# A change to a kernel

A Trainium2 kernel in raw Bass. Each change is traced through the code before it is run; then its result is given, and at the end why.

## The inputs

From the reference program:

~~~python
kernel_name = 'mk_seq_preln_d2_jaxref_r8_31c526'
~~~

The reference program's inputs, by name, type and shape:

~~~text
L0_attn_x: float32 [2, 1024, 128]
L0_attn_Wq: float32 [128, 128]
L0_attn_bq: float32 [128]
L0_attn_Wk: float32 [128, 128]
L0_attn_bk: float32 [128]
L0_attn_Wv: float32 [128, 128]
L0_attn_bv: float32 [128]
L0_attn_Wo: float32 [128, 128]
L0_attn_bo: float32 [128]
L0_ffn_w_gate: float32 [352, 128]
L0_ffn_w_up: float32 [352, 128]
L0_ffn_w_down: float32 [128, 352]
L1_attn_log_A: float32 [128, 32]
L1_attn_B_w: float32 [32, 128]
L1_attn_B_b: float32 [32]
L1_attn_C_w: float32 [32, 128]
L1_attn_C_b: float32 [32]
L1_attn_D_skip: float32 [128]
L1_attn_dt_w: float32 [128, 128]
L1_attn_dt_b: float32 [128]
L1_ffn_gate_w: float32 [128, 8]
L1_ffn_w1: float32 [8, 128, 512]
L1_ffn_b1: float32 [8, 512]
L1_ffn_w2: float32 [8, 512, 128]
L1_ffn_b2: float32 [8, 128]
~~~

## The kernel

This version passes the check below. Parts that the changes do not touch are left out, as marked.

~~~python
from contextlib import ExitStack
import numpy as np
import concourse.bass as bass
from concourse import mybir
F32 = mybir.dt.float32
BF16 = mybir.dt.bfloat16
F32R = mybir.dt.float32r
I32 = mybir.dt.int32
ALU = mybir.AluOpType
ACT = mybir.ActivationFunctionType
AX = mybir.AxisListType
P = 128
# ... lines 13 to 17 left out
BANK = 512
# ... lines 19 to 21 left out
HD = D // HEADS
QUAD = 4
PASSES = BATCH * HEADS // QUAD
QC = QUAD * HD
KT = SEQ // P
PARTS = 3
PROD = PARTS * PARTS * HD
ROWS = 96
ATT_SCALE = 1.0 / float(np.sqrt(np.float32(HD)))
VW = 16
STEPS = 2 * KT
MAX_TILES = 2
PASS_TILES = QUAD * KT
LEAD = 22
SETS = 3
BELOW = float(np.nextafter(np.float32(1.0), np.float32(0.0)))
EXP_BITS = 0x7F800000
HALF_BIT = 0x00400000
PAIRS = TILES // 2
FFN = 352
PEEL = 12
RING = 4
QB = 16
NSTATE = 32
ROUNDS = NSTATE // RING
TURNED_FROM = 3
EXPERTS = 8
HIDDEN = 512
HT = HIDDEN // P
UNITS = 2 * CHUNKS
WF = 6 * D + FFN
QMAX = 4 * FFN
def build_kernel(nc, i, out):
    ctx = ExitStack()
    def sb(name, shape, dt=F32):
        return ctx.enter_context(nc.sbuf_tensor(name, shape, dt))
    def sem(name):
        return ctx.enter_context(nc.semaphore(name))
    with ctx:
        ps = ctx.enter_context(nc.psum_tensor("ps", [P, 8, BANK], F32))
        x = sb("x", [P, TILES, D])
        xc = sb("xc", [P, TILES, D])
        sq = sb("sq", [P, TILES, D])
        xt = sb("xt", [P, TOKENS])
        ident = sb("ident", [P, P])
        stat = sb("stat", [P, 4, TILES])
        zero = sb("zero", [P, 2])
        none_b = sb("none_b", [P, 2], BF16)
        expo = sb("expo", [P, TILES])
        wf = sb("wf", [P, WF])
        wfq = sb("wfq", [P, WF])
        wgu_t = sb("wgu_t", [P, 2, FFN])
        wd_t = sb("wd_t", [P, 3, D])
        wdt = sb("wdt", [P, D])
        wbc = sb("wbc", [P, 2, D])
        cols = sb("cols", [P, 4])
        log_a = sb("log_a", [P, NSTATE])
        sel = sb("sel", [P, NSTATE])
        sel_b = sb("sel_b", [P, NSTATE], BF16)
        wgate = sb("wgate", [P, EXPERTS])
        b1r = sb("b1r", [EXPERTS * HT, P])
        b2 = sb("b2", [EXPERTS, D])
        tri = sb("tri", [P, EXPERTS, EXPERTS])
        ssm_t = sb("ssm_t", [P, 3, D])
        b1t = sb("b1t", [P, (EXPERTS + 2) * HT])
        b1_now = sb("b1_now", [P, 2, HT])
        phase = ExitStack()
        def sb(name, shape, dt=F32):
            return phase.enter_context(nc.sbuf_tensor(name, shape, dt))
        w4 = sb("w4", [P, 4, D])
        perm = sb("perm", [P, 2, P])
        cos = sb("cos", [P, SEQ])
        sin = sb("sin", [P, SEQ])
# ... lines 95 to 105 stand in the diff
        bqk = sb("bqk", [P, 2])
        bperm = sb("bperm", [P, 2, 2])
        bv_all = sb("bv_all", [P, D])
        bo_all = sb("bo_all", [P, D])
        nmax = sb("nmax", [P, 2, 16])
        nmax_k = sb("nmax_k", [P, 2, 2, QUAD, 4])
        nmax_p = sb("nmax_p", [P, 32], BF16)
        nmax_t = sb("nmax_t", [P, 2, 32], BF16)
        o_sb = sb("o_sb", [P, 2, BANK])
        den = sb("den", [P, BATCH, HEADS * SEQ // P])
        rden = sq[:].rearrange("p (b t) c -> p b (t c)", b=BATCH)
        num = sb("num", [P, TOKENS])
        phase.close()
        fx = sb("fx", [P, 2, QMAX])
        fe = sb("fe", [P, 2, QMAX])
        fblk = sb("fblk", [P, 2, 3, QMAX // QB])
        hid = sb("hid", [P, 2, QMAX])
        hid_q = sb("hid_q", [P, 2, QMAX])
        hid_t = sb("hid_t", [P, 3, BANK])
        gu = sb("gu", [P, 2, 2, QMAX])
        phase.close()
        cbr = sb("cbr", [P, RING, SEQ])
        abar = sb("abar", [P, RING, SEQ])
        hst = sb("hst", [P, RING, SEQ])
        hc = sb("hc", [P, RING, SEQ])
        dtx = sb("dtx", [P, TOKENS])
        ln_u = sb("ln_u", [P, SEQ])
        a_neg = sb("a_neg", [P, NSTATE])
        dt = sb("dt", [P, TOKENS])
        zt = sb("zt", [P, TOKENS])
        bc32 = sb("bc32", [P, 2, TOKENS])
        bcp = sb("bcp", [P, TOKENS], BF16)
        dtb = sb("dtb", [P, 2, KT, D])
        dtxt = sb("dtxt", [P, BATCH, KT, D])
        bt = sb("bt", [P, BATCH, KT, NSTATE])
        phase.close()
        w12 = [t[:, 0:2 * HIDDEN].rearrange("p (m c) -> p m c", c=HIDDEN) for t in (wf, wfq)]
        w12_h = sb("w12_h", [P, 2, 2, HIDDEN], F32R)
        w12_l = sb("w12_l", [P, 2, 2, HIDDEN], F32R)
        xh = sb("xh", [P, TOKENS], F32R)
        xl = sb("xl", [P, TOKENS], F32R)
        act_t = sb("act_t", [P, 2, HT, BANK])
        act_h = sb("act_h", [P, 2, HT, BANK], F32R)
        act_l = sb("act_l", [P, 2, HT, BANK], F32R)
        gate = sb("gate", [P, 2, TOKENS])
        term = sb("term", [P, BANK])
        acc = sb("acc", [P, TOKENS])
        lg = sb("lg", [P, TILES, EXPERTS])
        gt = sb("gt", [P, TILES, EXPERTS, EXPERTS])
        eq = sb("eq", [P, TILES, EXPERTS, EXPERTS])
        rank = sb("rank", [P, TILES, EXPERTS])
        is01 = sb("is01", [P, 2, TILES, EXPERTS])
        top = sb("top", [P, 6, TILES])
        comb = sb("comb", [P, TILES, EXPERTS])
        comb_t = sb("comb_t", [EXPERTS, TOKENS])
        phase.close()
        q_dram = nc.dram_tensor("q_dram", (PASSES, 2, PARTS, QC, BANK), BF16, kind="Internal").ap()
        k_dram = nc.dram_tensor("k_dram", (PASSES, 2, PARTS, QC, BANK), BF16, kind="Internal").ap()
        o_dram = nc.dram_tensor("o_dram", (PASSES, P, SEQ), F32, kind="Internal").ap()
        c_dram = nc.dram_tensor("c_dram", (EXPERTS, TOKENS), F32, kind="Internal").ap()
        s_dram = nc.dram_tensor("s_dram", (BATCH, NSTATE, SEQ), F32, kind="Internal").ap()
# ... lines 167 to 176 left out
        s_v1 = sem("s_v1")
# ... lines 178 to 192 left out
        s_qk = [sem(f"s_qk{n}") for n in range(SETS)]
# ... lines 194 to 198 left out
        s_st = sem("s_st")
        s_exp = sem("s_exp")
        s_pv = sem("s_pv")
# ... lines 202 to 226 left out
        s_w34 = sem("s_w34")
        s_dtw_ps = sem("s_dtw_ps")
        s_dtw = sem("s_dtw")
        s_zps = sem("s_zps")
        s_z = sem("s_z")
        s_e = sem("s_e")
        s_u = sem("s_u")
        s_ln = sem("s_ln")
        s_dt = sem("s_dt")
        s_bp = sem("s_bp")
        s_bp2 = sem("s_bp2")
        s_bp3 = sem("s_bp3")
        s_rest3 = sem("s_rest3")
        s_bc = sem("s_bc")
        s_a = sem("s_a")
        s_abar = sem("s_abar")
        s_bb = sem("s_bb")
        s_dxt_ps = sem("s_dxt_ps")
        s_dxt = sem("s_dxt")
        s_dtb = sem("s_dtb")
        s_tdb = sem("s_tdb")
        s_c_out = [sem(f"s_c_out{n}") for n in range(BATCH)]
        s_c = [sem(f"s_c{n}") for n in range(RING)]
        s_dbx = sem("s_dbx")
        s_scan = sem("s_scan")
        s_hc = sem("s_hc")
        s_y3 = sem("s_y3")
        s_selb = sem("s_selb")
        s_lgps = sem("s_lgps")
        s_diff = sem("s_diff")
        s_ediff = sem("s_ediff")
        s_comb = sem("s_comb")
        s_combt_ps = sem("s_combt_ps")
        s_combt = sem("s_combt")
        s_b2 = sem("s_b2")
        s_l1 = sem("s_l1")
        s_gelu = sem("s_gelu")
        s_l2 = sem("s_l2")
        s_moe = sem("s_moe")
        s_acc = sem("s_acc")
        s_mstep = sem("s_mstep")
        s_xh = sem("s_xh")
        s_xl = sem("s_xl")
        s_w_h = sem("s_w_h")
        s_w_l = sem("s_w_l")
        s_act_h = sem("s_act_h")
        s_act_l = sem("s_act_l")
        s_term = sem("s_term")
        s_comb_out = sem("s_comb_out")
        s_gate = [sem(f"s_gate{n}") for n in range(2)]
        s_back = sem("s_back")
        s_final = sem("s_final")
        block = ctx.enter_context(nc.Block())
        count = {"dve": 0, "pool": 0}
        def dve_step(ins):
            count["dve"] += 1
            ins.then_inc(s_v1, 1)
            nc.vector.wait_ge(s_v1, count["dve"])
        def pool_step(ins):
            count["pool"] += 1
            ins.then_inc(s_p1, 1)
# ... lines 288 to 293 stand in the diff
            return m >= TURNED_FROM and (m % 4 != 2 if m < 12 else m % 3 != 0)
        def turned_before(m):
            return sum(turned(j) for j in range(m))
        BT_BANK = (6, 4)
        Z_BANK, B_BANK, C_BANK = (3, 3, 4, 6), (2, 2, 7, 4), (1, 1, 5, 7)
        def norm_dve_a(k, h):
            a, b = h * TILES // 2, (h + 1) * TILES // 2
            dve_step(nc.vector.tensor_reduce(stat[:, 0, a:b], x[:, a:b, :], AX.X, ALU.add))
            dve_step(nc.vector.tensor_scalar(stat[:, 1, a:b], stat[:, 0, a:b], 1.0 / D, None, ALU.mult))
            if k % 2:
                nc.vector.wait_ge(s_turned, 4 * k)
            nc.vector.tensor_tensor(xc[:, a:b, :], x[:, a:b, :], bc(stat[:, 1, a:b], D),
                                    ALU.subtract).then_inc(s_centred, 1)
        def norm_dve_var(k, h):
            a, b = h * TILES // 2, (h + 1) * TILES // 2
            nc.vector.wait_ge(s_squared, 2 * k + h + 1)
            nc.vector.tensor_reduce(stat[:, 2, a:b], sq[:, a:b, :], AX.X, ALU.add).then_inc(s_var, 1)
        def norm_dve_scale(k, h):
            a, b = h * TILES // 2, (h + 1) * TILES // 2
            u = 2 * k + h
            nc.vector.wait_ge(s_rstd, u + 1)
            nc.vector.wait_ge(s_centred, u + 1)
            nc.vector.tensor_tensor(xc[:, a:b, :], xc[:, a:b, :], bc(stat[:, 3, a:b], D),
                                    ALU.mult).then_inc(s_normed, 1)
        def norm_dve_b(k, h):
            norm_dve_var(k, h)
            norm_dve_scale(k, h)
        def norm_act(k, h):
            a, b = h * TILES // 2, (h + 1) * TILES // 2
            u = 2 * k + h
            nc.scalar.wait_ge(s_centred, u + 1)
            if k:
                nc.scalar.wait_ge(s_var, u - 1)
            if k == 2:
                nc.scalar.wait_ge(s_turned, 4 * k + 2 * (h - 1))
            nc.scalar.activation(sq[:, a:b, :], xc[:, a:b, :], ACT.Square).then_inc(s_squared, 1)
        def norm_pool(k, h):
            a, b = h * TILES // 2, (h + 1) * TILES // 2
            u = 2 * k + h
            nc.gpsimd.wait_ge(s_var, u + 1)
            if k:
                nc.gpsimd.wait_ge(s_normed, u - 1)
            pool_step(nc.gpsimd.tensor_scalar(stat[:, 3, a:b], stat[:, 2, a:b], 1.0 / D, EPS, ALU.mult, ALU.add))
            nc.gpsimd.tensor_tensor(stat[:, 3, a:b], stat[:, 3, a:b], expo[:, a:b], ALU.pow).then_inc(s_rstd, 1)
        def turn_pe(k, g, bank=None):
            bank = g if bank is None else bank
            nc.tensor.wait_ge(s_normed, 2 * k + g // 2 + 1)
            if k:
                nc.tensor.wait_ge(s_xt, 4 * (k - 1) + g + 1)
            for j in range(4):
                mm = nc.tensor.transpose(ps[:, bank, j * P:(j + 1) * P], xc[:, 4 * g + j, :], ident[:])
            mm.then_inc(s_turned, 1)
        def turn_act(k, g, bank=None):
            bank = g if bank is None else bank
            nc.scalar.wait_ge(s_turned, 4 * k + g + 1)
            if k == 2:
                nc.scalar.wait_ge(s_gu, PAIRS * (1 + g // 2))
            if k == 3:
                nc.scalar.wait_ge(s_skip, BATCH)
            nc.scalar.activation(xt[:, g * BANK:(g + 1) * BANK], ps[:, bank, :], ACT.Copy).then_inc(s_xt, 1)
        X_PIECE = (1, 4)
        HID_PIECE = (2, 3, 5, 6)
        def blocks(ap):
            return ap.rearrange("p (b k) -> p b k", k=QB)
        def x_half(t, h):
            return t[:, 8 * h:8 * h + 8, :].rearrange("p t c -> p (t c)")
        def quant(n, src, dst, ready, free=None, scaled=None, before_last=None, reduced=None):
            w = src.shape[1]
            blk = fblk[:, n % 2, :, 0:w // QB]
            q, e = fx[:, n % 2, 0:w], fe[:, n % 2, 0:w]
            nc.vector.wait_ge(*ready)
            if n >= 2:
                nc.vector.wait_ge(s_quant, n - 1)
            dve_step(nc.vector.tensor_reduce(blk[:, 0], blocks(src), AX.X, ALU.max, apply_absolute_value=True))
            dve_step(nc.vector.tensor_scalar(blk[:, 1], blk[:, 0], 1.0 / 6.0, 1e-12, ALU.mult, ALU.max))
            dve_step(nc.vector.reciprocal(blk[:, 2], blk[:, 1]))
            if reduced:
                reduced()
            dve_step(nc.vector.scalar_tensor_tensor(blocks(q), blocks(src), BELOW, bc(blk[:, 2], QB), ALU.mult, ALU.mult))
            if scaled:
                scaled()
            dve_step(nc.vector.tensor_scalar(e.bitcast(I32), q.bitcast(I32), EXP_BITS, HALF_BIT,
                                             ALU.bitwise_and, ALU.bitwise_or))
            dve_step(nc.vector.tensor_scalar(e, e, 1.5, 2.0 ** 22, ALU.max, ALU.mult))
            dve_step(nc.vector.tensor_tensor(q, q, e, ALU.add))
            dve_step(nc.vector.tensor_tensor(q, q, e, ALU.subtract))
            if before_last:
                before_last()
            if free:
                nc.vector.wait_ge(*free)
# ... lines 384 to 390 stand in the diff
            xv = i["L0_attn_x"].rearrange("b (t p) c -> p (b t) c", p=P)
            for h in range(2):
                sp.dma_start(x[:, 8 * h:8 * h + 8, :], xv[:, 8 * h:8 * h + 8, :]).then_inc(s_x[h], 16)
            sp.dma_start(ident[:], i["ident"]).then_inc(s_const, 16)
            for n, w in enumerate(("Wq", "Wk", "Wv", "Wo")):
                sp.dma_start(w4[:, n, :], i["L0_attn_" + w]).then_inc(s_const, 16)
            sp.dma_start(perm[:], i["perm"].rearrange("n p c -> p n c")).then_inc(s_const, 16)
            for n, b in enumerate(("bq", "bk")):
                sp.dma_start(bqk[:, n:n + 1], i["L0_attn_" + b].rearrange("(p o) -> p o", o=1)).then_inc(s_const, 16)
            sp.dma_start(cos[:], i["cos"]).then_inc(s_const, 16)
            sp.dma_start(sin[:], i["sin"]).then_inc(s_const, 16)
            for b, t in (("bv", bv_all), ("bo", bo_all)):
                sp.dma_start(t[:], i["L0_attn_" + b].rearrange("(o c) -> o c", o=1).to_broadcast([P, D])).then_inc(s_const, 16)
            sp.wait_ge(s_fill, 1)
            for n in range(SETS):
                for k, t in enumerate((qs[n], ks[n])):
                    sp.dma_start(t[PROD:ROWS].rearrange("n f (a h) t -> n (f a) (h t)", h=2), fill[:, k]).then_inc(s_set, 16)
            sp.wait_ge(s_wfz, 1)
            for n, w in enumerate(("gate", "up")):
                src = i["L0_ffn_w_" + w]
                sp.dma_start(wf[:, 3 * n * D:(3 * n + 2) * D].rearrange("p (t c) -> p t c", c=D),
                             src[0:2 * P].rearrange("(t p) c -> p t c", p=P)).then_inc(s_wf, 16)
                sp.dma_start(wf[0:FFN - 2 * P, (3 * n + 2) * D:(3 * n + 3) * D], src[2 * P:FFN]).then_inc(s_wf, 16)
            sp.dma_start(wf[:, 6 * D:WF], i["L0_ffn_w_down"]).then_inc(s_wf, 16)
            col = lambda name: i["L1_attn_" + name].rearrange("(p o) -> p o", o=1)
            sp.dma_start(wdt[:], i["L1_attn_dt_w"]).then_inc(s_w34, 16)
            sp.dma_start(cols[:, 0:1], col("dt_b")).then_inc(s_w34, 16)
            sp.dma_start(cols[:, 3:4], col("D_skip")).then_inc(s_w34, 16)
            for n in range(4):
                rows = slice(NSTATE * n, NSTATE * (n + 1))
                for m, w in enumerate("BC"):
                    sp.dma_start(wbc[rows, m], i[f"L1_attn_{w}_w"]).then_inc(s_w34, 16)
                    sp.dma_start(cols[rows, 1 + m:2 + m], col(w + "_b")).then_inc(s_w34, 16)
            sp.dma_start(log_a[:], i["L1_attn_log_A"]).then_inc(s_w34, 16)
            sp.dma_start(sel[:], i["sel"]).then_inc(s_w34, 16)
            sp.dma_start(wgate[:], i["L1_ffn_gate_w"]).then_inc(s_w34, 16)
            sp.dma_start(b1r[:], i["L1_ffn_b1"].rearrange("e (h p) -> (e h) p", p=P)).then_inc(s_w34, 16)
            sp.dma_start(b2[:], i["L1_ffn_b2"]).then_inc(s_w34, 16)
            sp.dma_start(tri[:], i["tri"]).then_inc(s_w34, 16)
            def store_parts(u):
                c, kind = divmod(u, 2)
                sp.wait_ge(s_part3, u + 1)
                dst = (q_dram, k_dram)[kind]
                for g in range(QUAD):
                    sp.dma_start(dst[4 * (c // 2) + g, c % 2].rearrange("n c t -> c n t"),
                                 parts[QC * g:QC * g + QC, u % CHUNKS]).then_inc(s_parts_out[u % CHUNKS], 16)
            def load_heads(it, p, f):
                for h in range(QUAD):
                    q, k = (t[bass.ds(it, 1), f].rearrange("o n (d h) t -> (o n d) h t", h=QUAD)[0:2 * HD, h]
                            for t in (q_dram, k_dram))
                    sp.dma_start(km[p][32 * h:32 * h + 32, f], k.unsqueeze(0).to_broadcast([2, 2 * HD, BANK])).then_inc(s_qm[p], 16)
                    for a in range(2):
                        sp.dma_start(qm[p][32 * h + 16 * a:32 * h + 16 * a + 16, f],
                                     q[HD * a:HD * a + HD].unsqueeze(0).to_broadcast([2, HD, BANK])).then_inc(s_qm[p], 16)
            def load(it, p):
                for f in range(2):
                    sp.dma_start(qs[p][0:PROD, f], q_dram[bass.ds(it, 1), f].rearrange(
                        "o n (d h) t -> (o n d) (h t)", h=QUAD).unsqueeze(1).to_broadcast([PARTS * HD, PARTS, QUAD * BANK])).then_inc(s_qk[p], 16)
# ... lines 449 to 455 stand in the diff
                    sp.dma_start(
                        qs[p][PROD:PROD + 2, half].rearrange("n h (q t) -> n (h q) t", t=P)[:, :, 32 * z:32 * z + 32],
                        nmax_t[32 * z:32 * z + 32, half, :]).then_inc(s_nrow[half], 16)
            def store_out(it, half):
                sp.wait_ge(s_o, 2 * it + half + 2)
                sp.dma_start(o_dram[bass.ds(it, 1), :, half * BANK:(half + 1) * BANK].rearrange("o r t -> (o r) t"),
                             o_sb[:, half, :]).then_inc(s_o_out[half], 16)
            for u in range(CHUNKS):
                store_parts(u)
            for n in range(CHUNKS):
                sp.wait_ge(s_parts_out[n], 16 * QUAD)
            sp.wait_ge(s_set, 16 * 2 * SETS)
            load(0, 0)
            load(1, 1)
            load_heads(1, 1, 0)
            store_maxima(0, 0, 0)
            load_heads(1, 1, 1)
            load(2, 2)
            def one_pass(it, p, more, again=None, meanwhile=None):
                store_maxima(it, p, 1)
                if it + 2 < PASSES:
                    for f in range(2):
                        load_heads(it + 2, (p + 2) % SETS, f)
                if it == 0:
                    for u in range(CHUNKS, 2 * CHUNKS):
                        store_parts(u)
                    for n in range(CHUNKS):
                        sp.wait_ge(s_parts_out[n], 16 * QUAD * 2)
                store_out(it, 0)
                if more:
                    store_maxima(it + 1, (p + 1) % SETS, 0)
                if meanwhile:
                    meanwhile()
                store_out(it, 1)
                if again is not None:
                    sp.wait_ge(s_pv, STEPS * (it + 1))
                    load(again, p)
            def load_out(b):
                sp.wait_ge(s_o_out[0], 16 * (4 * b + 4 + 1))
                sp.wait_ge(s_o_out[1], 16 * (4 * b + 4 + 1))
                rows = o_dram[4 * b:4 * b + 4].rearrange("q (h r) t -> (q h) r t", r=32)
                sp.dma_start(den[:, b], rows[:, HD]).then_inc(s_od[b], 16)
                sp.dma_start(num[:, b * SEQ:(b + 1) * SEQ], rows[:, 0:HD]).then_inc(s_num, 16)
            def load_denominators(b):
                sp.wait_ge(s_rden, b + 1)
                sp.dma_start(r_dram[b].rearrange("h (c t) -> (h c) t", c=P // HEADS), den[:, b]).then_inc(s_od[b], 16)
                sp.wait_ge(s_od[b], 32)
                sp.dma_start(rden[:, b], r_dram[b].unsqueeze(1).to_broadcast([HEADS, HD, SEQ])).then_inc(s_num, 16)
                sp.wait_ge(s_num, 32 * (b + 1))
                sp.sem_inc(s_ready, 1)
            for it in range(PASSES):
                one_pass(it, it % SETS, it < PASSES - 1, it + SETS if it + SETS < PASSES else None,
                         {4: lambda: load_out(0), 5: lambda: load_denominators(0)}.get(it))
            load_out(1)
            load_denominators(1)
            def load_expert(e, p):
                sp.dma_start(w12[p][:, 0], i["L1_ffn_w1"][bass.ds(e, 1)].rearrange("o c h -> c (o h)")).then_inc(s_w12[p], 16)
                sp.dma_start(w12[p][:, 1].rearrange("p (t c) -> p t c", c=D),
                             i["L1_ffn_w2"][bass.ds(e, 1)].rearrange("o (t p) c -> p (o t) c", p=P)).then_inc(s_w12[p], 16)
            def load_gate(e, p):
                sp.dma_start(gate[:, p], c_dram[bass.ds(e, 1)].to_broadcast([P, TOKENS])).then_inc(s_gate[p], 16)
# ... lines 517 to 553 left out
        def _(pool):
            nc.gpsimd.memset(zero[:], 0.0)
            nc.gpsimd.memset(none_b[:], 0.0)
            nc.gpsimd.memset(fill[:, 0], 0.0)
            nc.gpsimd.memset(fill[:, 1], 1.0).then_inc(s_fill, 1)
# ... lines 559 to 562 left out
            for n in range(SETS):
                ins = nc.gpsimd.memset(vq[n][:], 1.0)
# ... lines 565 to 570 left out
            for u in range(2 * CHUNKS):
# ... lines 572 to 575 left out
                nc.gpsimd.tensor_tensor(rest[:, b], rot[:, b, 2], parts[:, u % CHUNKS, 0], ALU.subtract).then_inc(s_rest, 1)
# ... lines 577 to 579 left out
            def values(it, p):
                nc.gpsimd.tensor_copy(vq[p][:, :, :, 0:HD], v[:, bass.ds(it, 1)].rearrange(
# ... lines 582 to 585 left out
            with pool.Fori(1, PASSES // SETS) as r:
                for p in range(SETS):
                    pool.wait_ge(s_pv, STEPS * (SETS * (r - 1) + p + 1))
                    values(SETS * r + p, p)
            for p in range(PASSES % SETS):
                pool.wait_ge(s_pv, STEPS * (SETS * (PASSES // SETS - 1) + p + 1))
# ... lines 592 to 597 left out
                m = NSTATE * b + n
                pool.wait_ge(s_scan, m + 1)
                pool.wait_ge(s_c[slot], 16 * (NSTATE // RING * b + turn + 1))
                if not (isinstance(m, int) and m < RING):
                    pool.wait_ge(s_y3, m - RING + 1)
                nc.gpsimd.tensor_tensor(hc[:, slot], hst[:, slot], cbr[:, slot], ALU.mult).then_inc(s_hc, 1)
            def outflows(b, k):
                for n in range(RING):
                    outflow(b, RING * k + n, n, k)
            pool.wait_ge(s_normed, 6)
            for b in range(BATCH):
                pool.wait_ge(s_dt, 2 * (b + 1))
                if b == 0:
                    outflows(0, 0)
                with pool.Fori(0 if b else 1, ROUNDS) as k:
                    outflows(b, k)
            def split_weights(e, p):
                pool.wait_ge(s_w12[p], 16 * (e + 2 - p))
                nc.gpsimd.tensor_tensor(w12_h[:, p], w12[p], zero[:].unsqueeze(2).to_broadcast([P, 2, HIDDEN]),
                                        ALU.subtract).then_inc(s_w_h, 1)
                pool.wait_ge(s_w_h, e + 1)
                nc.gpsimd.tensor_tensor(w12_l[:, p], w12[p], w12_h[:, p].bitcast(F32), ALU.subtract).then_inc(s_w_l, 1)
            pool.wait_ge(s_hc, BATCH * NSTATE)
            norm_pool(3, 0)
            pool.wait_ge(s_rstd, 7)
            split_weights(0, 0)
            pool.wait_ge(s_w_l, 1)
            norm_pool(3, 1)
            pool.wait_ge(s_rstd, 8)
            split_weights(1, 1)
            with pool.Fori(1, EXPERTS // 2) as k:
                for p in range(2):
                    split_weights(2 * k + p, p)
        @block.scalar
        def _(act):
            for h in range(2):
                norm_act(0, h)
            act.wait_ge(s_wt_ps, 1)
            nc.scalar.activation(wt[:, 0:4, :], ps[:, 4, :], ACT.Copy).then_inc(s_wt, 1)
            nc.scalar.activation(wt[:, 4:6, :], ps[:, 5, 0:2 * D], ACT.Copy).then_inc(s_wt, 1)
            nc.scalar.activation(bperm[:], ps[:, 5, 2 * D:2 * D + 4].rearrange("p (n k) -> p n k", k=2), ACT.Copy).then_inc(s_wt, 1)
            def second_part(u):
                act.wait_ge(s_rest, u + 1)
                nc.scalar.activation(parts[:, u % CHUNKS, 1], rest[:, u % 2], ACT.Copy).then_inc(s_part2, 1)
            turn_act(0, 0)
            turn_act(0, 1)
            for u in range(2 * CHUNKS):
                b = u % 2
                act.wait_ge(s_rope, u + 1)
                if u >= CHUNKS:
                    act.wait_ge(s_parts_out[u % CHUNKS], 16 * QUAD)
                nc.scalar.activation(parts[:, u % CHUNKS, 0], rot[:, b, 2], ACT.Copy).then_inc(s_part1, 1)
                if u:
                    second_part(u - 1)
                if u == 2:
                    turn_act(0, 2)
                    turn_act(0, 3)
            second_part(2 * CHUNKS - 1)
            def one_pass(it, first, between={}):
                for s in range(STEPS):
                    if s in between:
# ... lines 659 to 668 stand in the diff
                evacuate(it, 1)
            def evacuate(it, half):
                act.wait_ge(s_pv, STEPS * it + KT * (half + 1))
                act.wait_ge(s_o_out[half], 16 * (it + 1))
                nc.scalar.activation(o_sb[:, half], ps[:, 7], ACT.Copy).then_inc(s_o, 1)
            for half in range(2):
                act.sem_inc(s_o_out[half], 16)
            with act.Fori(0, PASSES // SETS) as r:
                for p in range(SETS):
                    one_pass(SETS * r + p, 4 * STEPS * p)
            one_pass(PASSES - 2, 0)
            def turned_weights():
                act.wait_ge(s_wft_ps, 1)
                nc.scalar.activation(wgu_t[:], ps[:, 1:3, 0:FFN], ACT.Copy).then_inc(s_wft, 1)
                nc.scalar.activation(wd_t[:, 0:2], ps[:, 3, 0:2 * D].rearrange("p (t c) -> p t c", c=D), ACT.Copy).then_inc(s_wft, 1)
                nc.scalar.activation(wd_t[0:FFN - 2 * P, 2], ps[0:FFN - 2 * P, 3, 2 * D:3 * D], ACT.Copy).then_inc(s_wft, 1)
            def turned_x(g, bank):
                act.wait_ge(s_turned, 4 + g + 1)
                act.wait_ge(s_v_ps, 4)
                nc.scalar.activation(xt[:, g * BANK:(g + 1) * BANK], ps[:, bank, :], ACT.Copy).then_inc(s_xt, 1)
            def turned_hidden(g):
                for j in range(3):
                    rows = min(P, FFN - j * P)
                    act.wait_ge(s_ht_ps, 3 * g + j + 1)
                    if g:
                        act.wait_ge(s_down, g)
                    nc.scalar.activation(hid_t[0:rows, j], ps[0:rows, 4 + j], ACT.Copy).then_inc(s_ht, 1)
            def evacuated(p):
                g, m = divmod(p, 2)
                w = slice(m * 2 * FFN, (m + 1) * 2 * FFN)
                if g >= 2:
                    act.wait_ge(s_hid, 2 * g - 2)
                act.wait_ge(s_gu, 2 * p + 1)
                nc.scalar.activation(gu[:, g % 2, 0, w].rearrange("p (t c) -> p t c", c=FFN), ps[:, 0:2, 0:FFN],
                                     ACT.Silu).then_inc(s_silu, 1)
                act.wait_ge(s_gu, 2 * p + 2)
                nc.scalar.activation(gu[:, g % 2, 1, w].rearrange("p (t c) -> p t c", c=FFN), ps[:, 2:4, 0:FFN],
                                     ACT.Copy).then_inc(s_silu, 1)
            one_pass(PASSES - 1, 4 * STEPS, {
                8: lambda: norm_act(1, 0),
                13: turned_weights})
            turned_x(0, 0)
            turned_x(1, 1)
            for p in range(4):
                evacuated(p)
            turned_hidden(0)
            norm_act(1, 1)
            turned_hidden(1)
            turned_x(2, 4)
            turned_x(3, 5)
            def z_projected(c):
                w = slice(c * BANK, (c + 1) * BANK)
                act.wait_ge(s_zps, 3 * c + 1)
                nc.scalar.activation(zt[:, w], ps[:, Z_BANK[c]], ACT.Identity, bias=cols[:, 0:1]).then_inc(s_z, 1)
            def softplus_exp(b):
                w = slice(b * SEQ, (b + 1) * SEQ)
                act.wait_ge(s_z, 2 * (b + 1))
                nc.scalar.activation(dt[:, w], zt[:, w], ACT.Abs).then_inc(s_e, 1)
                act.wait_ge(s_e, 2 * b + 1)
                nc.scalar.activation(dt[:, w], dt[:, w], ACT.Exp, scale=-1.0).then_inc(s_e, 1)
            def first_parts(b):
# ... lines 730 to 742 left out
            def factors(m):
# ... lines 744 to 746 left out
                nc.scalar.activation(abar[:, m % RING], dt[:, b * SEQ:(b + 1) * SEQ], ACT.Exp,
# ... lines 748 to 783 left out
            nc.scalar.activation(a_neg[:], log_a[:], ACT.Exp).then_inc(s_a, 1)
# ... lines 785 to 852 left out
            nc.scalar.activation(top[:, 3], top[:, 2], ACT.Exp).then_inc(s_ediff, 1)
# ... lines 854 to 871 left out
        def _(dve):
# ... lines 873 to 882 left out
            for u in range(2 * CHUNKS):
# ... lines 884 to 889 left out
                nc.vector.scalar_tensor_tensor(rot[:, b, 0], ps[:, 4 + 2 * b], bperm[:, 0, kind:kind + 1],
                                               cos[:, t0:t0 + BANK], ALU.add, ALU.mult)
                ins = nc.vector.scalar_tensor_tensor(rot[:, b, 1], ps[:, 5 + 2 * b], bperm[:, 1, kind:kind + 1],
# ... lines 893 to 895 left out
                nc.vector.tensor_tensor(rot[:, b, 2], rot[:, b, 0], rot[:, b, 1], ALU.add).then_inc(s_rope, 1)
# ... lines 897 to 1170 left out
        def _(pe):
# ... lines 1172 to 1184 left out
                    turn_pe(0, 2)
                    turn_pe(0, 3)
                c, kind = divmod(u, 2)
                pe.wait_ge(s_xt, c + 1)
                if u >= 2:
                    pe.wait_ge(s_rope_read, u - 1)
                for n in range(2):
                    mm = nc.tensor.matmul(ps[:, 4 + 2 * (u % 2) + n], wt[:, 2 * kind + n, :],
                                          xt[:, c * BANK:(c + 1) * BANK], start=True, stop=True)
                mm.then_inc(s_proj, 1)
            for g in range(4):
                pe.wait_ge(s_xt, 4)
                for j in range(4):
                    t = 4 * g + j
                    mm = nc.tensor.matmul(ps[:, g, j * P:(j + 1) * P], xt[:, t * P:(t + 1) * P], wt[:, 4, :],
                                          start=True, stop=True)
                mm.then_inc(s_v_ps, 1)
            def score_half(it, p, t, kk):
                half, h, q = t // 16, t % 16 // 4, t % 4
                if kk == 0 and not (isinstance(it, int) and it == 0 and t < 2):
                    pe.wait_ge(s_max, 32 * it + t - 1)
                mm = nc.tensor.matmul(ps[:, 2 * (t % 2) + kk], qs[p][:, half, h, q * P:(q + 1) * P],
                                      ks[p][:, kk, h, :], start=True, stop=True)
                if kk == 1:
                    mm.then_inc(s_score, 1)
            def score_pair(it, p, u):
                half, qt, kk, pair = u // 16, u % 16 // 4, u % 4 // 2, u % 2
                pe.wait_ge(s_max, 32 * it + u - 1)
                for n in range(2):
                    rows = slice(32 * (2 * pair + n), 32 * (2 * pair + n + 1))
                    mm = nc.tensor.matmul(ps[:, 2 * pair + n], qm[p][rows, half, qt * P:(qt + 1) * P],
                                          km[p][rows, kk, :], start=True, stop=True)
                mm.then_inc(s_score, 1)
            def tiles_ahead(it, p, s, more):
                for n in range(MAX_TILES):
                    t = LEAD + MAX_TILES * s + n
                    if t < PASS_TILES:
                        yield it, p, t
                    elif more:
                        yield it + 1, (p + 1) % SETS, t - PASS_TILES
            def one_pass(it, p, first, more, loads=None, between={}):
                for s in range(STEPS):
                    if s in between:
                        between[s]()
                    half, kt = divmod(s, KT)
                    if kt == 0:
                        pe.wait_ge(s_nrow[half], 64 * (it + 1))
                    if more and LEAD + MAX_TILES * s == PASS_TILES:
                        pe.wait_ge(s_qm[(p + 1) % SETS], HEAD_LOADS * loads)
                    if s == 0:
                        pe.wait_ge(s_qk[p], LOADS * loads)
                    todo = list(tiles_ahead(it, p, s, more))
                    for j in range(QUAD):
                        n = 4 * s + j
                        if n >= 3:
                            pe.wait_ge(s_exp, 4 * STEPS * it + n - 2)
                        nc.tensor.matmul(ps[:, 4 + (first + n) % 3], ks[p][:, kt // 4, j, kt % 4 * P:(kt % 4 + 1) * P],
                                         qs[p][:, half, j, :], start=True, stop=True).then_inc(s_st, 1)
                        for tile in todo[len(todo) * j // 4:len(todo) * (j + 1) // 4]:
                            if tile[0] == 0:
                                score_half(*tile, 0)
# ... lines 1246 to 1253 stand in the diff
                if s == 0:
                    pe.wait_ge(s_vq, it + 1)
                if kt == 0:
# ... lines 1257 to 1263 stand in the diff
            pe.wait_ge(s_v, 4)
            for t in range(LEAD):
                score_half(0, 0, t, 0)
                score_half(0, 0, t, 1)
            for it in range(PASSES - 1):
                one_pass(it, it % SETS, 4 * STEPS * it, True, it // SETS + 1)
            def project_out(b):
                pe.wait_ge(s_att, b + 1)
                if b:
                    pe.wait_ge(s_exp, 4 * STEPS * PASSES)
                for g in (2 * b, 2 * b + 1):
                    for j in range(4):
                        t = 4 * g + j
                        mm = nc.tensor.matmul(ps[:, 4 * b + g % 2, j * P:(j + 1) * P], num[:, t * P:(t + 1) * P], wt[:, 5, :],
                                              start=True, stop=True)
                    mm.then_inc(s_y, 1)
            def turn_weights():
                pe.wait_ge(s_quant, 1)
                pe.wait_ge(s_res, 2)
                for n in range(2):
                    for j in range(3):
                        rows = min(P, FFN - j * P)
                        nc.tensor.transpose(ps[:, 1 + n, j * P:j * P + rows], wfq[0:rows, (3 * n + j) * D:(3 * n + j + 1) * D],
                                            ident[0:rows, 0:rows])
                for j in range(3):
                    rows = min(P, FFN - j * P)
                    mm = nc.tensor.transpose(ps[0:rows, 3, j * D:(j + 1) * D], wfq[:, 6 * D + j * P:6 * D + j * P + rows], ident[:])
                mm.then_inc(s_wft_ps, 1)
            def turn_x(g, bank):
                for j in range(4):
                    mm = nc.tensor.transpose(ps[:, bank, j * P:(j + 1) * P], sq[:, 4 * g + j, :], ident[:])
                mm.then_inc(s_turned, 1)
            def gate_up(p):
                if p % 4 == 0:
                    pe.wait_ge(s_xt, 4 + p // 2 + 2)
                for n in range(2):
                    if p:
                        pe.wait_ge(s_silu, 2 * p - 1 + n)
                    for t in range(2):
                        mm = nc.tensor.matmul(ps[:, 2 * n + t, 0:FFN], xt[:, (2 * p + t) * P:(2 * p + t + 1) * P],
                                              wgu_t[:, n, :], start=True, stop=True)
                    mm.then_inc(s_gu, 1)
            def turn_hidden(g):
                pe.wait_ge(s_quant, HID_PIECE[g] + 1)
                for j in range(3):
                    rows = min(P, FFN - j * P)
                    if g:
                        pe.wait_ge(s_ht, 3 * g - 3 + j + 1)
                    for t in range(4):
                        mm = nc.tensor.transpose(ps[0:rows, 4 + j, t * P:(t + 1) * P],
                                                 hid_q[:, g % 2, t * FFN + j * P:t * FFN + j * P + rows], ident[:])
                    mm.then_inc(s_ht_ps, 1)
            def down(g):
                pe.wait_ge(s_ht, 3 * g + 3)
                if g:
                    pe.wait_ge(s_res, 4 + g)
                else:
                    pe.wait_ge(s_o, 2 * PASSES + 1)
                for t in range(4):
                    for j in range(3):
                        rows = min(P, FFN - j * P)
# ... lines 1325 to 1332 left out
            one_pass(PASSES - 1, 1, 4 * STEPS, False, PASSES // SETS + 1, between={6: lambda: project_out(0), 12: turn_weights})
# ... lines 1334 to 1355 left out
            def project(c):
                pe.wait_ge(s_xt, 8 + c // 2 * 2 + 2)
                for n, bank in enumerate((Z_BANK[c], B_BANK[c], C_BANK[c])):
                    if c in (1, 3):
                        if (c, n) == (1, 0):
                            pe.wait_ge(s_z, 1)
                        elif c == 1:
                            pe.wait_ge(s_bc, n)
                        elif n == 1:
                            pe.wait_ge(s_z, 3)
                        elif n == 2:
# ... lines 1367 to 1380 left out
            def fill(m):
# ... lines 1382 to 1431 left out
            fill(0)
            fill(1)
            turn_dtx(0)
            turn_b(0)
            fill(2)
# ... lines 1437 to 1439 left out
            fill(3)
            project(2)
            fill(4)
            project(3)
            for m in range(LAG + 1, BATCH * NSTATE):
                if m == NSTATE:
                    pe.wait_ge(s_bp3, 2)
                fill(m)
# ... lines 1448 to 1541 left out
def constants():
# ... lines 1543 to 1547 left out
    order = np.arange(P).reshape(HEADS // QUAD, QUAD, HD).transpose(0, 2, 1).ravel()
# ... lines 1549 to 1576 left out
~~~

## The check

Each version is built for the chip and then run in the instruction-level simulator with its race detector on. The run must end, and the outputs must be finite and agree with the reference within bounds. A version can fail by a data race, a semaphore race, a deadlock, NaN or inf, wrong values, a read of memory that it has not written, or a refusal by the build. The simulator fills memory that was never written with NaN and refuses most reads of bytes that still belong to an earlier tile. The race detector takes semaphore waits and drains, with what follows from them, as order. Queue order serves between TensorE's matmuls and transposes, except in the row-tile case below; on another engine it does not order a compute instruction's write after an earlier compute instruction's read, whatever the distance. It also counts as data races, when nothing orders them, two engines on one PSUM bank and 32-partition quadrant, reads included; two matmuls from different row tiles of one tiling mode into one bank and quadrant; and two Pool instructions in which different Q7 cores both read or both write the same 16 partitions, the cores being counted from each operand's start partition. A wait on an engine's compute instruction covers its earlier compute instructions. Most reads of SBUF or PSUM bytes last written under another tensor's name are refused, padding included.

## Change 1, to the kernel above

~~~diff
--- before.py
+++ after.py
@@ -95,11 +95,12 @@
         rot = sb("rot", [P, 2, 3, BANK])
         rest = sb("rest", [P, 2, BANK])
         parts = sb("parts", [P, CHUNKS, PARTS, BANK], BF16)
-        fill = sb("fill", [4 * (ROWS - PROD), 2, 2 * BANK], BF16)
+        prob_2 = sb("prob_2", [P, 2, BANK])
+        fill = prob_2[0:4 * (ROWS - PROD)].bitcast(BF16)
         stacks = [[sb(f"{w}{n}", [ROWS, 2, QUAD, BANK], BF16) for w in ("qs", "ks")] for n in reversed(range(SETS))][::-1]
         qs, ks = ([pair[n] for pair in stacks] for n in range(2))
         qm, km = ([sb(f"{w}{n}", [P, 2, BANK], BF16) for n in range(SETS)] for w in ("qm", "km"))
-        prob = sb("prob", [P, 8, BANK])
+        prob = sb("prob", [P, 10, BANK])
         vq = [sb(f"vq{n}", [P, KT, QUAD, VW]) for n in range(SETS)]
         v = sb("v", [P, PASSES, KT, QC])
         wt = sb("wt", [P, 6, D])
@@ -288,6 +289,9 @@
             nc.gpsimd.wait_ge(s_p1, count["pool"])
         def bc(ap2, n):
             return ap2.unsqueeze(2).to_broadcast([ap2.shape[0], ap2.shape[1], n])
+        def prob_at(n):
+            n = n % 12
+            return prob[:, n] if n < 10 else prob_2[:, n - 10]
         def inflow_ps(m):
             return ps[:, 2 * (m % 2):2 * (m % 2) + 2, :]
         def turned(m):
@@ -384,7 +388,7 @@
             nc.vector.tensor_tensor(blocks(dst), blocks(q), bc(blk[:, 1], QB), ALU.mult).then_inc(s_quant, 1)
         N_CONST = 6 + 4 + 2
         N_W34 = 3 + 16 + 6
-        LOADS = 16 * (2 * (PARTS + 1) + 1)
+        LOADS = 16 * 2 * (PARTS + 1)
         HEAD_LOADS = 16 * 2 * 3 * QUAD
         @block.sync
         def _(sp):
@@ -449,7 +453,6 @@
                     for a in range(PARTS):
                         sp.dma_start(ks[p][HD * PARTS * a:HD * PARTS * (a + 1), f], k_dram[bass.ds(it, 1), f].rearrange(
                             "o n (d h) t -> d (o n) (h t)", h=QUAD)).then_inc(s_qk[p], 16)
-                sp.dma_start(qs[p][PROD:PROD + 2], fill[0:16, 0, 0:BANK]).then_inc(s_qk[p], 16)
             def store_maxima(it, p, half):
                 sp.wait_ge(s_nmax, 2 * it + half + 1)
                 for z in range(4):
@@ -659,10 +662,10 @@
                         between[s]()
                     for j in range(4):
                         n = 4 * s + j
-                        if j == 0 and s >= 2:
-                            act.wait_ge(s_pv, STEPS * it + s - 1)
+                        if j == 0 and s >= 3:
+                            act.wait_ge(s_pv, STEPS * it + s - 2)
                         act.wait_ge(s_st, 4 * STEPS * it + n + 1)
-                        nc.scalar.activation(prob[:, n % 8], ps[:, 4 + (first + n) % 3], ACT.Exp,
+                        nc.scalar.activation(prob_at(n), ps[:, 4 + (first + n) % 3], ACT.Exp,
                                              scale=ATT_SCALE).then_inc(s_exp, 1)
                     if s == KT:
                         evacuate(it, 0)
@@ -1246,8 +1249,12 @@
                                 score_half(*tile, 1)
                             else:
                                 score_pair(*tile)
-                        if s >= 1 and j == (QUAD - 1 if todo else QUAD - 2):
-                            products(it, p, s - 1)
+                        if j == (QUAD - 1 if todo else QUAD - 2):
+                            if s % 2 == 0 and s >= 2:
+                                products(it, p, s - 2)
+                                products(it, p, s - 1)
+                            elif s == STEPS - 1:
+                                products(it, p, s - 1)
                 products(it, p, STEPS - 1)
             def products(it, p, s):
                 half, kt = divmod(s, KT)
@@ -1257,7 +1264,7 @@
                     pe.wait_ge(s_o, 2 * it + half + 1)
                 pe.wait_ge(s_exp, 4 * STEPS * it + 4 * s + 4)
                 for j in range(QUAD):
-                    mm = nc.tensor.matmul(ps[32 * j:32 * j + VW, 7], vq[p][:, kt, j, :], prob[:, (4 * s + j) % 8],
+                    mm = nc.tensor.matmul(ps[32 * j:32 * j + VW, 7], vq[p][:, kt, j, :], prob_at(4 * s + j),
                                           start=(kt == 0), stop=(kt == KT - 1))
                 mm.then_inc(s_pv, 1)
             pe.wait_ge(s_qk[0], LOADS)
~~~

### Trace

Step 1. Hunks in order.
- Allocation: `fill` (SBUF, bf16) becomes a bitcast view of partitions 0 to 95 of the new fp32 `prob_2`. `prob` goes from 8 to 10 slots.
- `prob_at(n)`: slot n % 12; 0 to 9 in `prob`, 10 and 11 in `prob_2`.
- `LOADS` and `load`: one DMA per load removed (zeros into `qs[p][PROD:PROD+2]`), threshold on `s_qk` lowered.
- ACT `one_pass`: the `s_pv` wait starts at s = 3 with value s - 2; exp writes `prob_at(n)`.
- PE `one_pass`: products issued two at a time on even steps, with a tail.
- PE `products`: moving operand from `prob_at(4 * s + j)`.

Step 2. Shapes of the view. VW = 16 and PARTS² * HD ≤ 96 give HD = 8, so PROD = 72 and `4 * (ROWS - PROD)` = 96. `prob_2` is [128, 2, 512] fp32, 4096 bytes a partition; the bf16 view of 96 partitions is [96, 2, 1024], exactly the old shape. The `fill[:, 0]`, `fill[:, 1]` and `fill[:, k]` uses keep their shapes. In the PE block `def fill(m)` is a local name, so it does not touch the buffer.

Step 3. Space, in bytes per partition, with D = 128, SEQ = 1024, TOKENS = 2048, TILES = 16, CHUNKS = 4, PASSES = 8, HEADS = 16.
- Persistent: x, xc, sq, xt 32768; ident, stat, zero, none_b, expo 844; wf and wfq 8960; wgu_t, wd_t, wdt, wbc 5888; cols to wgate 368; b1r, b2, tri 1280; ssm_t 1536; b1t, b1_now 192. Sum 51836.
- Phase 1: w4 to parts 39936; prob_2 4096; six stacks 49152; qm, km 12288; prob 20480; vq 6144; v 8192; wt 3072; bqk to bo_all 1048; nmax group 576; o_sb 4096; den 1024; num 8192. Sum 158296.

The total is 210132 against about 208 KiB, the usable size that the Trainium skill's SBUF page gives. That leaves about 2,700 bytes, more than small alignment gaps on these tensors would take. The later phases are smaller (about 75840, 133248 and below), so this is the peak, and it fits.

Step 4. Do moved addresses break the overlays? Everything up to the stacks and qm/km keeps its offset, because `prob_2` has the size of `fill`. Phase 2 ends at 75840, below `prob` at 105472. `hid_q` (35904 to 47168) covers `prob_2` (39936 to 44032). It holds quantised hidden values, which need `gate_up` results; those matmuls come after the last pass on PE, hence after every read of `prob_2`. Phase 3 reaches 133248, over `prob`, `vq` and the start of `v`, all finished long before. The DVE lines that write `hid_q` are left out, but the dependence on `s_gu` stands in `evacuated`.

Step 5. The shared bytes of `fill`: could ACT write `prob_2` while set-up DMAs still read it? SP does `sp.wait_ge(s_set, 16 * 2 * SETS)` = 96, all six fill DMAs, before `load(0, 0)`. PE waits `s_qk[0]`, then issues ST matmuls; ACT waits `s_st` before any exp. Exp n = 10 is thus after the last fill read. The one later reader of `fill`, in `load`, is the removed DMA. The two views carry one tensor name, and each exp writes its whole slot before `products` reads it.

Step 6. `LOADS`: per f one `qs` and three `ks` DMAs, two f, so 8 * 16 = 128 = 16 * 2 * 4. The waits `LOADS * loads` match.

Step 7. Was the zeroing of rows 72 and 73 needed? Only `score_half` reads all 96 rows while they must be zero, and `tile[0] == 0` restricts it to pass 0; set 0 has its zeros from the set-up DMAs. From pass 1 on, `score_pair` uses `qm` and `km`. `store_maxima` writes, per half, 2 rows by 16 by 32 for four z: 4096 elements = 2 * 4 * 512, the complete half. PE waits `s_nrow[half]` at kt = 0 before the ST matmuls read it. In pass 0 half 1 is still zero while tiles 22 to 31 are scored, as `store_maxima(0, 0, 1)` waits for `s_nmax` 2.

Does the removed DMA take an order with it? `store_maxima(it + 3, p, 0)` overwrites rows read in pass it. SP has already passed `sp.wait_ge(s_pv, STEPS * (it + 1))` in `one_pass(it)`, which also follows PE's `s_nrow` waits. Both the old reads and the old DMA writes are ordered.

Step 8. Slot reuse inside a pass. At s = 3, n = 12 goes to slot 0, last read by products(0); the wait is `s_pv` ≥ 16·it + 1, met by products(0). At s = 8, slots of step 5: wait + 6, products(5). At s = 15: wait + 13, products(12). Each is exactly three steps back.

Step 9. Slot reuse across passes. 64 % 12 = 4, so step 15 uses slots 0 to 3, and step 0 of the next pass writes slots 0 to 3 again with no `s_pv` wait for s < 3. Is that a race? Exp n = 0 of pass it + 1 waits `s_st` ≥ 64(it + 1) + 1. That ST matmul is issued after `products(it, p, STEPS - 1)`, and the skill's TensorE page says matmuls start and end in program order. All reads of the old pass are covered, for steps 1 and 2 also. The `Fori` on ACT uses n within the pass, so slots stay static and agree with PE.

Step 10. Are all products issued? Step 2: 0, 1; step 4: 2, 3; up to step 14: 12, 13; step 15: 14; after the loop: 15. Each once, in order, so `s_pv` and the start and stop flags at kt = 0 and 7 hold.

Step 11. Deadlock by later products. PE at step 3, n = 15, waits for 13 exps; exp 12 needs products(0), issued in step 2. Step 5, n = 23, needs exp 20, which needs products(2), step 4. Step 6, n = 27, needs exp 24, which needs products(3), step 4. Step 15, n = 63, needs exp 60, products(12), step 14. Each lies earlier in PE's queue.

Half change: ACT runs `evacuate(it, 0)` after its step 8 and waits for products(7), issued in PE step 8. With todo empty, products come at j = 2, before n = 35, and need only exps 0 to 31. PE step 9, n = 39, needs exp 36, after that evacuation. products(8) waits `s_o` in step 10. No cycle. `evacuate(it, 1)` needs products(15), issued before the next pass.

Step 12. Last pass hooks. ACT's `norm_act(1, 0)` at step 8 depends on `project_out(0)`, at the head of PE step 6; `turned_weights` at ACT step 13 needs `turn_weights` at PE step 12. PE reaches step 12 with exps of step 11, whose wait + 9 is products(8), issued in step 10. The DVE lines between are left out, but nothing printed ties them to products.

Step 13. Nothing found stands as a fault. The riskiest new access is the exp into slots 0 to 3 at the start of a pass, where step 15 used the same slots; `act.wait_ge(s_st, 4 * STEPS * it + n + 1)` closes it. The remaining doubt is the space margin of about 2,700 bytes. The forecast is that the version will pass.

Verdict before the run: it passes the check (chance of passing: 87 in 100).

### Result

The version passed the check. It also gave the right result on a Trainium2 chip.

## Why change 1 passed

A near version failed with a data race:

~~~text
RaceCondition: Single-core race (core 0)
WRITE(fe) without proper synchronization with prior op WRITE(rot) which is Activation instruction #521, but this WRITE is only synchronized with Activation instructions through #520.
Prior Instruction I-2176 : ACT Activation wait:S[s_st]>=481 out=[dt.float32@rot_set:[[3072, 128], [1, 512]]] in=[dt.float32@ps_set+2048:[[4096, 128], [1, 512]], 0, 0.3535533966440824, 0] func=ActivationFunctionType.Exp  update:S[s_exp]++1
[cut]
~~~

From that version to this one (the hunks that bear on the fault; 3 others are left out):

~~~diff
--- before.py
+++ after.py
@@ -96,9 +96,10 @@
         rest = sb("rest", [P, 2, BANK])
         parts = sb("parts", [P, CHUNKS, PARTS, BANK], BF16)
-        fill = sb("fill", [4 * (ROWS - PROD), 2, 2 * BANK], BF16)
+        prob_2 = sb("prob_2", [P, 2, BANK])
+        fill = prob_2[0:4 * (ROWS - PROD)].bitcast(BF16)
         stacks = [[sb(f"{w}{n}", [ROWS, 2, QUAD, BANK], BF16) for w in ("qs", "ks")] for n in reversed(range(SETS))][::-1]
         qs, ks = ([pair[n] for pair in stacks] for n in range(2))
         qm, km = ([sb(f"{w}{n}", [P, 2, BANK], BF16) for n in range(SETS)] for w in ("qm", "km"))
-        prob = sb("prob", [P, 8, BANK])
+        prob = sb("prob", [P, 10, BANK])
         vq = [sb(f"vq{n}", [P, KT, QUAD, VW]) for n in range(SETS)]
         v = sb("v", [P, PASSES, KT, QC])
@@ -291,5 +292,5 @@
         def prob_at(n):
             n = n % 12
-            return prob[:, n] if n < 8 else rot[:, (n - 8) // 3, (n - 8) % 3]
+            return prob[:, n] if n < 10 else prob_2[:, n - 10]
         def inflow_ps(m):
             return ps[:, 2 * (m % 2):2 * (m % 2) + 2, :]
~~~

The place most open to failure is where the four extra exp slots live. `phase.close()` lets later tensors reuse these bytes, so a new slot is safe only if whatever is allocated over it is written after the last attention access.

In the near version `prob_at` sent slots 8 to 11 to `rot`. `rot` spans phase bytes 11264 to 23552, and `fe` spans 11264 to 22528. The message names the pair: WRITE(fe) against an Exp into `rot`. Its `s_st` wait, 481 = 64·7 + 32 + 1, means pass 7, n = 32, slot 8, so the last pass was still writing. Likely `fe` comes from the first `quant`, since `turn_weights` waits for `s_quant` 1 inside that pass; the call is not printed.

Here `return prob[:, n] if n < 10 else prob_2[:, n - 10]` leaves `rot` alone. `prob` starts at 105472, beyond phase two's 75840. `prob_2` (39936 to 44032) lies under `hid_q`, whose values need `evacuated(p)`, which ACT issues after its last `one_pass` and which waits on `gate_up` matmuls.

The deciding rule comes from the code's layout and the message: reuse of bytes by another engine needs a wait covering the earlier accesses. The near version on the chip is not run.

The trace in hindsight. The forecast was right. Step 4 decided it: it placed `prob_2` under `hid_q` and `prob` beyond 75840, and ordered the `hid_q` writes after the last pass. The offsets and the total of 210132 recount correctly, as do the waits in steps 8 to 11. 

Step 4 leans on left-out `gate_up` calls and `hid_q` writes; step 12 leans on left-out DVE lines, as it says. Step 2's HD = 8 does not follow from its bound alone, but the message's scale 0.35355 confirms it. Step 13 ranked slot reuse between passes as riskiest, while the near run points to the overlay treated in step 4. The result settles the doubt over the margin of about 2,700 bytes and, for the printed order, deadlock.

To carry over. When a change puts live data into an existing buffer whose bytes a later phase reuses, compute which later tensor covers those bytes and find the wait that orders that tensor's first write after the last new access.
